# A change to a kernel

A Trainium2 kernel in raw Bass. Each change is traced through the code before it is run; then its result is given, and at the end why.

## The inputs

From the reference program:

~~~python
kernel_name = 'mk_vit_tower_cls_d1_tok_img768_r4_4bf7af'
~~~

The reference program's inputs, by name, type and shape:

~~~text
x: float32 [4, 3, 64, 64]
cls_tok: float32 [1, 1, 192]
L0_tok_W0: float32 [64, 48]
L0_tok_b0: float32 [64]
L0_tok_W1: float32 [64, 192]
L0_tok_b1: float32 [64]
L0_tok_W2: float32 [64, 768]
L0_tok_b2: float32 [64]
L0_tok_Wf: float32 [192, 192]
L0_tok_bf: float32 [192]
L0_tok_idx0: int32 [4096]
L0_tok_idx1: int32 [1024]
L0_tok_idx2: int32 [256]
L0_attn_w_qkv: float32 [192, 576]
L0_attn_w_proj: float32 [192, 192]
L0_attn_b_proj: float32 [192]
L0_ffn_router_w: float32 [192, 8]
L0_ffn_router_b: float32 [8]
L0_ffn_w1: float32 [8, 192, 512]
L0_ffn_w2: float32 [8, 192, 512]
L0_ffn_w3: float32 [8, 512, 192]
~~~

## The kernel

This version passes the check below. Parts that the changes do not touch are left out, as marked.

~~~python
from contextlib import ExitStack
import concourse.bass as bass
from concourse import mybir
ALU = mybir.AluOpType
ACT = mybir.ActivationFunctionType
AX_X = mybir.AxisListType.X
F32 = mybir.dt.float32
F32R = mybir.dt.float32r
HIGH_BITS = -(1 << 12)
BF16 = mybir.dt.bfloat16
I32 = mybir.dt.int32
U32 = mybir.dt.uint32
B = 4
GRID = 64
CH = 3
GP = 16
N = GRID * GRID // GP
S = N + 1
C = 192
KH = C // 2
EMB = 64
H = 8
D = C // H
HG = 4
G = H // HG
HP = 32
GH = HG * D
P = 128
HALVES = N // P
TILES = B * HALVES + 1
CLS = TILES - 1
E = 8
HID = 512
HC = HID // P
ROW = C + 4
REG = (B * S + P - 1) // P * P
SLOTS = (B * S + E * (P - 1)) // P
MIN_SLOTS = (B * S + P - 1) // P
STEPS = 3
assert (MIN_SLOTS - 3) % STEPS == 0
PAD_ROW = E * REG
NO_ROW = 1 << 20
EPS = 1e-5
SCALE = float(D) ** -0.5
G1 = 2
G2 = 8
N1, N2 = N // 4, N // 16
V0, V1, V2 = CH, CH * 4, CH * 16
L0, L1, L2 = GP * V0, GP * V1, GP * V2
GATHERS = GP // G2 + GP // G1 + HALVES * GP
COL1 = GP // G2
COL0 = COL1 + GP // G1
K_ID = 0
K_I1 = K_ID + P
K_MQ = K_I1 + 2 * HALVES * P
K_M8 = K_MQ + HG
K_SEL = K_M8 + G * H
K_E = K_SEL + G * P
K_BASE = K_E + E
K_TRI = K_BASE + E
K_ONE = K_TRI + P
K_J = K_ONE + P
NJ = REG // P
K_LE = K_J + E * NJ
K_S = K_LE + E * E
K_S128 = K_S + SLOTS * E
K_END = K_S128 + SLOTS
def build(nc, pix0, pix1, pix2, idx, lw, wft, lb, bf, cls_tok, wqkv, wproj, bproj, rw, rb, w1, w2, w3,
          consts, interp2, out):
    with ExitStack() as ctx:
        def sb(name, shape, dt=F32):
            return ctx.enter_context(nc.sbuf_tensor(name, shape, dt))
        area = sb("area", [P, 2 * H * HALVES * S])
        def carve(at, *shape):
            n = 1
            for size in shape[1:]:
                n *= size
            names = " ".join("abcd"[:len(shape) - 1])
            sizes = dict(zip("abcd", shape[1:]))
            return area[0:shape[0], at:at + n].rearrange(f"p ({names}) -> p {names}", **sizes), at + n
        def sem(name):
            return ctx.enter_context(nc.semaphore(name))
        scratch = nc.dram_tensor("routed_rows", (PAD_ROW + P, ROW), F32, kind="Internal").ap()
        psum = ctx.enter_context(nc.psum_tensor("psum", [P, 8, 512], F32))
        bank = [psum[:, i, :] for i in range(8)]
        k = sb("k", [P, K_END])
        ident = k[:, K_ID:K_ID + P]
        idx_sb = sb("idx_sb", [P, GATHERS], I32)
        lw_sb, at = carve(0, EMB, L0 + L1 + L2)
        wft_sb, at = carve(at, EMB, 3, C)
        lb_sb = sb("lb_sb", [EMB, 3])
        lb_rep = sb("lb_rep", [EMB, 3, B * N2])
        bf_sb = sb("bf_sb", [1, C])
        wqkv_sb = sb("wqkv_sb", [KH, 2, 3 * C])
        outs = sb("outs", [P, B * G * S])
        ot = outs[:, :].rearrange("p (b g s) -> p b g s", b=B, g=G)
        wv_pad = outs[0:KH, 0:2 * H * HP].rearrange("p (t h d) -> p t h d", t=2, h=H)
        wproj_sb = sb("wproj_sb", [P, G, C])
        bproj_sb = sb("bproj_sb", [P, C])
        rw_sb = sb("rw_sb", [KH, 2, E])
        rb_sb = sb("rb_sb", [P, E])
        w12_sb = sb("w12_sb", [KH, E * 2 * 2 * HID])
        w3_sb = sb("w3_sb", [P, E * HC * C])
        tri_bf = sb("tri_bf", [P, P], BF16)
        one_bf = sb("one_bf", [P, P], BF16)
        px0, at = carve(at, P, HALVES * GP, B * V0)
        px1, at = carve(at, P, GP // G1, B * V1)
        px2, at = carve(at, P, GP // G2, B * V2)
        px0b, at = carve(at, P, B, GP * V0)
        px1b, at = carve(at, P, B, L1 // G1)
        px2b, at = carve(at, P, B, L2 // G2)
        px1t, at = carve(at, L1 // G1, G1, B, N1)
        px2t, at = carve(at, L2 // G2, G2, B, N2)
        c1, at = carve(at, L1 // G1, G1, C)
        c2, at = carve(at, L2 // G2, G2, C)
        tok_l, at = carve(at, P, B, HALVES, P)
        tok_r = sb("tok_r", [P, C])
        f1, at = carve(at, P, 2, C)
        cls_x = sb("cls_x", [B, C])
        stat1 = sb("stat1", [P, TILES, 6])
        mv1 = sb("mv1", [P, TILES, 2])
        half_neg = sb("half_neg", [P, TILES])
        rstd1 = sb("rstd1", [P, TILES])
        xn1, _ = carve(0, P, B, C)
        xn1c = sb("xn1c", [B, C])
        xt1 = sb("xt1", [KH, 2, B, S])
        v_sb = sb("v_sb", [P, B, HALVES, H, HP])
        vcls = sb("vcls", [P, G, B])
        q_sb = sb("q_sb", [GH, S])
        W = S + 1
        parts = sb("parts", [GH, 4, W])
        q_lo, q_hi, k_hi, k_lo = (parts[:, i, 0:n] for i, n in enumerate((N, N, S, S)))
        stack = sb("stack", [3 * D, 2, HG, 2, W])
        q_cls = sb("q_cls", [GH, 2, G, H])
        k_sb = sb("k_sb", [GH, 2, G, S])
        nmax = sb("nmax", [P, H, HALVES])
        den = sb("den", [P, H, HALVES])
# ... lines 138 to 146 left out
        rpt = sb("rpt", [P, 2, S])
        part = sb("part", [P, S])
        rpc = sb("rpc", [P, 2, G, 2])
        rows = sb("rows", [P, TILES, ROW])
# ... lines 151 to 162 left out
        chosen = sb("chosen", [P, TILES, E], BF16)
        place = sb("place", [P, 2, E])
        place2 = sb("place2", [P, 2, E])
        pos = sb("pos", [P, TILES])
        pos_i = sb("pos_i", [P, TILES], I32)
        empty = sb("empty", [P, 1, ROW])
        slot_i = sb("slot_i", [1, 3, SLOTS], I32)
        xs, at = carve(0, P, SLOTS * ROW)
        xs_i = xs[:, :].bitcast(I32)
        xn3, at = carve(at, P, C)
        xt3, at = carve(at, KH, 2, P)
        gate, at = carve(at, P, HID)
        hid, at = carve(at, P, HID)
        hid_t, at = carve(at, P, HC, P)
        o_bf = sb("o_bf", [P, C], BF16)
        y, at = carve(at, P, C)
        y_row = sb("y_row", [P, 1], U32)
        nt, at = carve(at, 1, E * NJ + 6 * E)
        upto, at = carve(at, 1, E * E + E)
        le, at = carve(at, 1, SLOTS * E)
        wle, at = carve(at, 1, SLOTS * E)
        slot_f, at = carve(at, 1, 2, SLOTS)
        slot_g, at = carve(at, 1, SLOTS)
        idx_in, lw_in, wft_in, k_in, int2_in, small_in, wqkv_in, attn_w_in, rout_w_in = (
            sem(n) for n in ("idx_in", "lw_in", "wft_in", "k_in", "int2_in", "small_in", "wqkv_in", "attn_w_in",
                             "rout_w_in"))
        w_in = [sem(f"w{e}_in") for e in range(E)]
        px2_in, px1_in = sem("px2_in"), sem("px1_in")
        px0_in = [sem(f"px0_in{i}") for i in range(HALVES)]
        px2_by_image, px1_by_image, px0_by_image = sem("px2_by_image"), sem("px1_by_image"), sem("px0_by_image")
        prep = sem("prep")
        consts_bf, lb_ready = sem("consts_bf"), sem("lb_ready")
        cw_mm, cw_ev = sem("cw_mm"), sem("cw_ev")
        clsn, cls_t, cls_ev, vcls_mm, vcls_ev = (sem(n) for n in ("clsn", "cls_t", "cls_ev", "vcls_mm", "vcls_ev"))
        px2_t, px2_ev, f2_mm, f2_ev = (sem(n) for n in ("px2_t", "px2_ev", "f2_mm", "f2_ev"))
        px1_t, px1_ev, f1_mm, f1_ev = (sem(n) for n in ("px1_t", "px1_ev", "f1_mm", "f1_ev"))
        px0_t, px0_ev = sem("px0_t"), sem("px0_ev")
        tok_mm, var1_ready, rstd1_ready, xn1_ready = (
            sem(n) for n in ("tok_mm", "var1_ready", "rstd1_ready", "xn1_ready"))
        xt1_t, xt1_ev, v_mm, v_ev = (sem(n) for n in ("xt1_t", "xt1_ev", "v_mm", "v_ev"))
        q_mm, q_in, k_mm, k_ev, qc_ev = (sem(n) for n in ("q_mm", "q_in", "k_mm", "k_ev", "qc_ev"))
        sc_mm, max_ready, exp_ready, p_t, pt_dve, pt_act, pv_mm = (
            sem(n) for n in ("sc_mm", "max_ready", "exp_ready", "p_t", "pt_dve", "pt_act", "pv_mm"))
        csc_mm, cmax_ready, cexp_ready, crp_ready, cp_t, cp_ev = (
            sem(n) for n in ("csc_mm", "cmax_ready", "cexp_ready", "crp_ready", "cp_t", "cp_ev"))
        q_hi_ready, q_lo_ready, k_hi_ready, k_lo_ready, st_in = (
            sem(n) for n in ("q_hi_ready", "q_lo_ready", "k_hi_ready", "k_lo_ready", "st_in"))
        ST = 16 * 3 * HG
        rp_rows_ready, col_ready = sem("rp_rows_ready"), sem("col_ready")
        rp_ready, rp_t, rp_ev, rpc_ready, part_ready, ot_ready = (
            sem(n) for n in ("rp_ready", "rp_t", "rp_ev", "rpc_ready", "part_ready", "ot_ready"))
        proj_mm, h2_ready, var2_ready, rstd2_ready, xn2_ready, xt2_t, xt2_ev = (
            sem(n) for n in ("proj_mm", "h2_ready", "var2_ready", "rstd2_ready", "xn2_ready", "xt2_t", "xt2_ev"))
        lg_mm, lg_ready, ntop_ready, pexp_ready, prob_ready, chosen_ready, rank_mm, place_ready, pos_ready = (
            sem(n) for n in ("lg_mm", "lg_ready", "ntop_ready", "pexp_ready", "prob_ready", "chosen_ready", "rank_mm",
                             "place_ready", "pos_ready"))
        row_ids, empty_ready, empty_out, row_out, cnt_mm, slots_ready = (
            sem(n) for n in ("row_ids", "empty_ready", "empty_out", "row_out", "cnt_mm", "slots_ready"))
        xs_in, xn3_ready, xt3_t, xt3_ev, up_mm, gate_ready, hid_ready, hid_t_t, hid_t_ev, down_mm, obf_ready, y_ready = (
            sem(n) for n in ("xs_in", "xn3_ready", "xt3_t", "xt3_ev", "up_mm", "gate_ready", "hid_ready", "hid_t_t",
                             "hid_t_ev", "down_mm", "obf_ready", "y_ready"))
        y_out, dve_done, h1_ready = (sem(n) for n in ("y_out", "dve_done", "h1_ready"))
        block = ctx.enter_context(nc.Block())
        MISC = (6, 7)
        HEADS = B * H
        PLAN = []
        for b in range(B):
            prev, nxt = b > 0, b + 1 < B
            PLAN += [
                [("k", G * b + 1)] + [("rk", b - 2)] * (b > 1),
                [("f", G * b - 1)] * prev + [("cs", b)],
                [],
                [("q", G * (b + 1))] * nxt + [("pj", b - 1)] * prev,
                [("k", G * (b + 1))] * nxt + [("ct", b)],
                [("f", G * b)],
                [("xr", b - 1)] * prev,
                [("q", G * (b + 1) + 1)] * nxt + [("lg", b - 1)] * prev,
            ]
        PLAN += [[("rk", B - 2)], [("f", G * B - 1)], [],
                 [("pj", B - 1), ("pj", B), ("xr", B - 1), ("lg", B - 1), ("xr", B), ("rk", B - 1), ("lg", B),
                  ("rk", B), ("cn", 0)]]
        TURN_LAG = 2
        VALUES_LAG = 6
        FIRST = [("q", 0), ("k", 0), ("q", 1)]
        SPARE = {task: bank[MISC[i % 2]] for i, task in enumerate(FIRST + sum(PLAN, []))}
        def after_slots(eng, signal, s, each=1):
            if not (isinstance(s, int) and s == 0):
                eng.wait_ge(signal, s * each)
        def used_slots(eng):
            eng.wait_ge(slots_ready, 1)
            return eng.value_load(slot_i[0:1, 2, 0:1], min_val=MIN_SLOTS, max_val=SLOTS)
        def while_used(eng, used, s, step, finish, state=None):
            if s == SLOTS:
                finish(s - 1, state)
                return
            with eng.If(used == s):
                finish(s - 1, state)
            with eng.If(used > s):
                while_used(eng, used, s + 1, step, finish, step(s, state))
        @block.sync
        def _(sp):
            sp.dma_start(idx_sb[:, :], idx).then_inc(idx_in, 16)
            sp.dma_start(lw_sb[:, :], lw).then_inc(lw_in, 16)
            sp.dma_start(wft_sb[:, :, :], wft).then_inc(wft_in, 16)
            sp.dma_start(tok_l[L0:P, :, :, :].rearrange("p b h n -> p (b h n)"), interp2).then_inc(int2_in, 16)
            sp.dma_start(wqkv_sb[:, :, :], wqkv.rearrange("(p t) n -> p t n", t=2)).then_inc(wqkv_in, 16)
            sp.dma_start(wproj_sb[:, :, :], wproj).then_inc(attn_w_in, 16)
            sp.dma_start(rw_sb[:, :, :], rw.rearrange("(p t) n -> p t n", t=2)).then_inc(rout_w_in, 16)
            sp.dma_start(rb_sb[:, :], rb.broadcast_to([P, E])).then_inc(rout_w_in, 16)
            sp.wait_ge(empty_ready, 1)
            sp.wait_ge(px0_in[1], 16 * GP)
            def clear_region(e):
                sp.dma_start(scratch[e * REG:(e + 1) * REG, :].rearrange("(p t) c -> p t c", p=P),
                             empty[:, :, :].broadcast_to([P, REG // P, ROW])).then_inc(empty_out, 16)
            def load_expert(e):
                for i, w in enumerate((w1, w2)):
                    at = (2 * e + i) * 2 * HID
                    sp.dma_start(w12_sb[:, at:at + 2 * HID],
                                 w[e].rearrange("(p t) n -> p (t n)", t=2)).then_inc(w_in[e], 16)
                sp.dma_start(w3_sb[:, e * HC * C:(e + 1) * HC * C],
                             w3[e].rearrange("(p t) n -> p (t n)", t=HC)).then_inc(w_in[e], 16)
            def stack_group(n):
                if n >= 2:
                    sp.wait_ge(sc_mm, HG * (n - 1))
                for signal in (q_hi_ready, q_lo_ready, k_hi_ready, k_lo_ready):
                    sp.wait_ge(signal, n + 1)
                for place, (q, k_) in enumerate(((1, 2), (0, 2), (1, 3))):
                    for h in range(HG):
                        sp.dma_start(stack[place * D:(place + 1) * D, n % 2, h, :, :],
                                     parts[h * D:(h + 1) * D, q:k_ + 1:k_ - q, :]).then_inc(st_in, 16)
            sp.dma_start(scratch[PAD_ROW:PAD_ROW + P, :], empty[:, 0, :]).then_inc(empty_out, 16)
            for n in range(B * G):
                if n < 2:
                    for e in range(n * E // 2, (n + 1) * E // 2):
                        clear_region(e)
                stack_group(n)
                load_expert(n)
            sp.wait_ge(slots_ready, 1)
            sp.wait_ge(row_out, 16 * TILES)
            def load_slot(s):
                first = sp.value_load(slot_i[0:1, 1, bass.ds(s, 1)], min_val=0, max_val=PAD_ROW)
                after_slots(sp, xs_in, s, 16)
                sp.dma_start(xs[:, bass.ds(s * ROW, ROW)], scratch[bass.ds(first, P), :]).then_inc(xs_in, 16)
            load_slot(0)
            with sp.Fori(1, SLOTS) as s:
                load_slot(s)
            sp.wait_ge(xs_in, 16 * SLOTS)
        def tiles(b):
            return (HALVES * b, HALVES, P) if b < B else (CLS, 1, B)
        @block.gpsimd
        def _(pool):
            def gather(dst, src, col, signal):
                pool.indirect_dma_start(
                    out=dst, out_offset=None, in_=src,
                    in_offset=bass.IndirectOffsetOnAxis(ap=idx_sb[:, col:col + 1].bitcast(U32), axis=0),
                ).then_inc(signal, 16)
            def inverse_deviation(dst, var, n, signal):
                pool.tensor_tensor(dst, var, half_neg[:, 0:n][0:dst.shape[0]], ALU.pow).then_inc(signal, 1)
            pool.wait_ge(idx_in, 16)
            for g in range(GP // G2):
                gather(px2[:, g, :], pix2, g, px2_in)
            for g in range(GP // G1):
                gather(px1[:, g, :], pix1, COL1 + g, px1_in)
            pool.wait_ge(prep, 2)
            pool.wait_ge(var1_ready, 1)
            inverse_deviation(rstd1[0:B, CLS:TILES], mv1[0:B, CLS, 1:2], 1, rstd1_ready)
            for g in range(GP):
                gather(px0[:, g, :], pix0, COL0 + g, px0_in[0])
            for g in range(GP):
                if g == 13:
                    pool.wait_ge(var1_ready, 2)
                    inverse_deviation(rstd1[:, 0:B], mv1[:, 0:B, 1], B, rstd1_ready)
                gather(px0[:, GP + g, :], pix0, COL0 + GP + g, px0_in[1])
            pool.iota(rows_i[:, 0:CLS, C + 3], [[S, B], [P, HALVES]], base=1,
                      channel_multiplier=1).then_inc(row_ids, 1)
            pool.iota(rows_i[0:B, CLS, C + 3:C + 4], [[0, 1]], base=0, channel_multiplier=S).then_inc(row_ids, 1)
            pool.wait_ge(var1_ready, 3)
            inverse_deviation(rstd1[:, B:2 * B], mv1[:, B:2 * B, 1], B, rstd1_ready)
            def scatter(t, n):
                pool.indirect_dma_start(
                    out=scratch, out_offset=bass.IndirectOffsetOnAxis(ap=pos_i[0:n, t:t + 1].bitcast(U32), axis=0),
                    in_=rows[0:n, t, :], in_offset=None).then_inc(row_out, 16)
            def row_deviations(b):
                pool.wait_ge(var2_ready, b + 1)
                t, n, m = tiles(b)
                inverse_deviation(rows[0:m, t:t + n, C + 1], vare[0:m, t:t + n], n, rstd2_ready)
            def send_rows(b):
                t, n, m = tiles(b)
                pool.wait_ge(pos_ready, b + 1)
                pool.wait_ge(rstd2_ready, b + 1)
                pool.wait_ge(row_ids, 2)
                if b == 0:
                    pool.wait_ge(empty_out, 16 * (E + 1))
                for i in range(n):
                    scatter(t + i, m)
            def low_part(n, dst, src, high, high_ready, signal):
                pool.wait_ge(high_ready, n + 1)
                if n:
                    pool.wait_ge(st_in, ST * n)
                pool.tensor_tensor(dst, src, high, ALU.subtract).then_inc(signal, 1)
            def low_queries(n):
                low_part(n, q_lo, q_sb[:, 0:N], q_hi, q_hi_ready, q_lo_ready)
            def low_keys(n):
                b, g = divmod(n, G)
                low_part(n, k_lo, k_sb[:, b % 2, g, :], k_hi, k_hi_ready, k_lo_ready)
            work = {"q": low_queries, "k": low_keys, "pj": row_deviations, "rk": send_rows}
            for kind, n in FIRST + sum(PLAN, []):
                if kind in work:
                    work[kind](n)
            def slot_out(s, _=None):
                pool.wait_ge(y_ready, s + 1)
                pool.indirect_dma_start(out=out, out_offset=bass.IndirectOffsetOnAxis(ap=y_row[:, 0:1], axis=0),
                                        in_=y[:, :], in_offset=None, bounds_check=B * S - 1,
                                        oob_is_err=False).then_inc(y_out, 16)
            used = used_slots(pool)
            for s in range(MIN_SLOTS):
                slot_out(s)
            while_used(pool, used, MIN_SLOTS, slot_out, lambda s, _: pool.wait_ge(y_out, 16 * (s + 1)))
        def probs_in(eng, hh):
            eng.wait_ge(pt_dve, (hh + 2) // 2)
            if hh >= 1:
                eng.wait_ge(pt_act, (hh + 1) // 2)
        @block.tensor
        def _(pe):
            def mm(dst, lhs, rhs, first, last):
                return pe.matmul(dst, lhs, rhs, start=first, stop=last)
            def keep_warm(n):
                for _ in range(n):
                    mm(bank[5][:, :], ident, k[:, 0:512], True, True)
            pe.wait_ge(lw_in, 16)
            pe.wait_ge(wft_in, 16)
            rounds = [[(0, L0, 0)], [(L0 + (L1 // G1) * g, L1 // G1, 1) for g in range(G1)]]
            rounds += [[(L0 + L1 + (L2 // G2) * g, L2 // G2, 2) for g in (j, j + 1)] for j in range(0, G2, 2)]
            for r, work in enumerate(rounds):
                if r >= 2:
                    pe.wait_ge(cw_ev, r - 1)
                for i, (at, m, level) in enumerate(work):
                    last = mm(bank[MISC[r % 2]][0:m, i * C:(i + 1) * C], lw_sb[:, at:at + m], wft_sb[:, level, :],
                              True, True)
                last.then_inc(cw_mm, 1)
# ... lines 403 to 442 left out
            for half in range(HALVES):
# ... lines 444 to 460 left out
                for b in range(B + 1):
                    n = half * B + b
                    if b < B:
                        pe.wait_ge(xn1_ready, n + 1)
                        if n >= 2:
                            pe.wait_ge(xt1_ev, n - 1)
                        for t in range(2):
                            last = pe.transpose(bank[MISC[b % 2]][0:KH, t * P:(t + 1) * P], xn1[:, b, t:C:2], ident)
                        last.then_inc(xt1_t, 1)
                    if b == 0:
                        continue
                    b, n = b - 1, n - 1
                    pe.wait_ge(xt1_ev, n + 1)
                    if n >= 2:
                        pe.wait_ge(v_ev, n - 1)
                    for t in range(2):
                        last = mm(bank[4 + b % 2][:, 0:C], xt1[:, t, b, half * P:(half + 1) * P],
                                  wqkv_sb[:, t, 2 * C:3 * C], t == 0, t == 1)
                    last.then_inc(v_mm, 1)
            def queries_or_keys(kind, n, dst):
                b, g = divmod(n, G)
                at = (0 if kind == "q" else C) + g * GH
                for t in range(2):
                    last = mm(dst[0:GH, 0:S], wqkv_sb[:, t, at:at + GH], xt1[:, t, b, :], t == 0, t == 1)
                last.then_inc(q_mm if kind == "q" else k_mm, 1)
            def class_scores(b, dst):
                pe.wait_ge(qc_ev, G * (b + 1))
                pe.wait_ge(k_ev, G * (b + 1))
                for g in range(G):
                    last = mm(dst[0:H, 0:S], q_cls[:, b % 2, g, :], k_sb[:, b % 2, g, :], g == 0, g == G - 1)
                last.then_inc(csc_mm, 1)
            def class_turn(b, dst):
                pe.wait_ge(crp_ready, b + 1)
                for i in range(HALVES):
                    pe.transpose(dst[:, i * H:(i + 1) * H], probs_c[:, i * P:(i + 1) * P], ident[0:H, 0:H])
                for g in range(G):
                    last = mm(dst[:, 32 + 2 * g:34 + 2 * g], k[0:H, K_SEL + g * P:K_SEL + (g + 1) * P], rp_c[:, :],
                              True, True)
                last.then_inc(cp_t, 1)
            def scores(hh):
                b, h = divmod(hh, H)
                if h % HG == 0:
                    pe.wait_ge(st_in, ST * (hh // HG + 1))
                if hh >= 2:
                    pe.wait_ge(exp_ready, 2 * (hh - 1))
                for i in range(HALVES):
                    last = mm(bank[2 * (hh % 2) + i][:, 0:S + 1],
                              stack[:, hh // HG % 2, h % HG, 0, i * P:(i + 1) * P].bitcast(F32R),
                              stack[:, hh // HG % 2, h % HG, 1, :].bitcast(F32R), True, True)
                last.then_inc(sc_mm, 1)
            def turn_probs(hh):
                h = hh % H
                pe.wait_ge(exp_ready, 2 * (hh + 1))
                if hh:
                    probs_in(pe, hh - 1)
                for i in range(HALVES):
                    for j in range(HALVES):
                        last = pe.transpose(bank[5][:, (j * HALVES + i) * P:(j * HALVES + i + 1) * P],
                                            probs[:, h, i, j * P:(j + 1) * P], ident)
                last.then_inc(p_t, 1)
            def values(n):
                b, g = divmod(n, G)
                probs_in(pe, HG * (n + 1) - 1)
                if g == 0:
                    pe.wait_ge(col_ready, b + 1)
                if n:
                    pe.wait_ge(part_ready, n)
                for j in range(HALVES):
                    for q in range(HG):
                        h = g * HG + q
                        last = mm(bank[4][q * HP:(q + 1) * HP, 0:S], v_sb[:, b, j, h, :], pt[:, h, j, :],
                                  j == 0, j == HALVES - 1)
                last.then_inc(pv_mm, 1)
            def factors(n, dst):
                pe.wait_ge(rp_rows_ready, n + 1)
                for w in range(2):
                    for i in range(HALVES):
                        at = (w * HALVES + i) * P
                        last = pe.transpose(dst[:, at:at + P], rp_rows[:, w, i, :], ident)
                last.then_inc(rp_t, 1)
            def project(b, dst):
                if b < B:
                    pe.wait_ge(ot_ready, G * (b + 1))
                n = HALVES if b < B else 1
                for i in range(n):
                    for g in range(G):
                        lhs, m = (ot[:, b, g, i * P:(i + 1) * P], P) if b < B else (ot[:, :, g, N], B)
                        last = mm(dst[0:m, i * C:(i + 1) * C], lhs, wproj_sb[:, g, :], g == 0, g == G - 1)
                last.then_inc(proj_mm, 1)
            def turn_rows(b, dst):
                _, n, m = tiles(b)
                pe.wait_ge(xn2_ready, b + 1)
                for i in range(n):
                    for t in range(2):
                        last = pe.transpose(dst[0:KH, (i * 2 + t) * P:(i * 2 + t) * P + m], xn2[0:m, i, t:C:2],
                                            ident[0:m, 0:m])
                last.then_inc(xt2_t, 1)
            def route(b, dst):
                _, n, m = tiles(b)
                pe.wait_ge(xt2_ev, b + 1)
                for i in range(n):
                    for t in range(2):
                        last = mm(dst[0:m, i * E:(i + 1) * E], xt2[:, i, t, 0:m], rw_sb[:, t, :], t == 0, t == 1)
                last.then_inc(lg_mm, 1)
            def rank(b, dst):
                t0, n, m = tiles(b)
                pe.wait_ge(chosen_ready, b + 1)
                for i in range(n):
                    for before in range(t0 + i):
                        mm(dst[0:m, i * E:(i + 1) * E], one_bf[:, 0:m], chosen[:, before, :], before == 0, False)
                    last = mm(dst[0:m, i * E:(i + 1) * E], tri_bf[0:m, 0:m], chosen[0:m, t0 + i, :], t0 + i == 0, True)
                last.then_inc(rank_mm, 1)
            def count(_, dst):
                for t in range(TILES):
                    m = P if t < CLS else B
                    last = mm(dst[0:1, 0:E], one_bf[0:m, 0:1], chosen[0:m, t, :], t == 0, t == TILES - 1)
                last.then_inc(cnt_mm, 1)
            work = {
                "q": (lambda n, dst: queries_or_keys("q", n, dst), q_in), "k": (lambda n, dst: queries_or_keys("k", n, dst), k_ev),
                "cs": (class_scores, cexp_ready), "ct": (class_turn, cp_ev), "f": (factors, rp_ev),
                "pj": (project, h2_ready), "xr": (turn_rows, xt2_ev), "lg": (route, lg_ready), "rk": (rank, place_ready),
                "cn": (count, slots_ready),
            }
            last_turns = []
            def spare(kind, n):
                if len(last_turns) >= 2:
                    before, m = last_turns[-2]
                    pe.wait_ge(work[before][1], m + 1)
                last_turns.append((kind, n))
                work[kind][0](n, SPARE[kind, n])
            pe.wait_ge(rout_w_in, 16 * 2)
            pe.wait_ge(attn_w_in, 16 * 2)
            pe.wait_ge(consts_bf, 2)
            pe.wait_ge(v_ev, 2 * B)
            for task in FIRST:
                spare(*task)
            for hh in range(len(PLAN)):
# ... lines 598 to 606 left out
            def slot_turn(s):
                pe.wait_ge(xn3_ready, s + 1)
                for t in range(2):
                    last = pe.transpose(bank[2][0:KH, t * P:(t + 1) * P], xn3[:, t:C:2], ident)
                last.then_inc(xt3_t, 1)
            def expert_of(s):
                return pe.value_load(slot_i[0:1, 0, bass.ds(s, 1)], min_val=0, max_val=E - 1)
            def slot_up(s, e):
                pe.wait_ge(xt3_ev, s + 1)
                for i in range(2):
                    for t in range(2):
                        last = mm(bank[i][:, :], xt3[:, t, :],
                                  w12_sb[:, bass.ds(e * (4 * HID) + (i * 2 + t) * HID, HID)], t == 0, t == 1)
                last.then_inc(up_mm, 1)
            def slot_down(s, e):
                pe.wait_ge(hid_t_ev, s + 1)
                after_slots(pe, obf_ready, s)
                for c in range(HC):
                    last = mm(bank[4][:, 0:C], hid_t[:, c, :], w3_sb[:, bass.ds(e * (HC * C) + c * C, C)],
                              c == 0, c == HC - 1)
                last.then_inc(down_mm, 1)
            def slot_turn_hidden(s):
                pe.wait_ge(hid_ready, s + 1)
                for c in range(HC):
                    last = pe.transpose(bank[3][:, c * P:(c + 1) * P], hid[:, c:HID:HC], ident)
                last.then_inc(hid_t_t, 1)
# ... lines 633 to 635 left out
            def slot_step(s, experts):
                before, e = experts
                slot_up(s, e)
                if not isinstance(s, int) or s + 1 < SLOTS:
                    slot_turn(s + 1)
                slot_down(s - 1, before)
                following = e, (expert_of(s + 1) if not isinstance(s, int) or s + 1 < SLOTS else e)
                slot_turn_hidden(s)
                return following
# ... lines 645 to 658 left out
        def _(act):
# ... lines 660 to 664 left out
            def copy(dst, src):
                return act.activation(dst, src, ACT.Copy)
# ... lines 667 to 680 left out
            def rows_turned(half, b):
                act.wait_ge(xt1_t, half * B + b + 1)
                copy(xt1[:, :, b, half * P:(half + 1) * P],
                     bank[MISC[b % 2]][0:KH, 0:2 * P].rearrange("p (t n) -> p t n", t=2)).then_inc(xt1_ev, 1)
            def values_made(half, b):
                act.wait_ge(v_mm, half * B + b + 1)
                copy(v_sb[:, b, half, :, 0:D],
                     bank[4 + b % 2][:, 0:C].rearrange("p (h d) -> p h d", h=H)).then_inc(v_ev, 1)
# ... lines 689 to 694 left out
            def queries(n, src):
                act.wait_ge(q_mm, n + 1)
                if n:
                    act.wait_ge(q_lo_ready, n)
                    act.wait_ge(qc_ev, n)
                act.activation(q_sb[:, :], src[0:GH, 0:S], ACT.Copy, scale=SCALE).then_inc(q_in, 1)
            def exps(hh):
                h = hh % H
                act.wait_ge(max_ready, hh + 1)
                if hh >= H:
                    act.wait_ge(p_t, hh - H + 1)
                    act.wait_ge(rp_ready, hh // HG - 1)
                for i in range(HALVES):
                    act.activation(probs[:, h, i, :], bank[2 * (hh % 2) + i][:, 0:S], ACT.Exp,
                                   bias=nmax[:, h, i:i + 1], accum_out=den[:, h, i:i + 1]).then_inc(exp_ready, 1)
            def turned_probs(hh):
                h = hh % H
                act.wait_ge(p_t, hh + 1)
                if hh >= H:
                    act.wait_ge(pv_mm, hh // HG - G + 1)
                copy(pt[:, h, :, 0:N], bank[5][:, :].rearrange("p (j n) -> p j n", j=2)).then_inc(pt_act, 1)
            def class_exps(b, src):
                act.wait_ge(cmax_ready, b + 1)
                if b:
                    act.wait_ge(cp_t, b)
                act.activation(probs_c[:, :], src[0:H, 0:S], ACT.Exp, bias=nmax_c[:, :],
                               accum_out=den_c[:, :]).then_inc(cexp_ready, 1)
            def factors(n, src):
                act.wait_ge(rp_t, n + 1)
                if n:
                    act.wait_ge(ot_ready, n)
                copy(rpt[:, :, 0:N], src[:, :].rearrange("p (w n) -> p w n", w=2)).then_inc(rp_ev, 1)
            def turned_rows(b, src):
                _, n, m = tiles(b)
                act.wait_ge(xt2_t, b + 1)
                if b:
                    act.wait_ge(lg_mm, b)
                src = src[0:KH, :].rearrange("p (i t n) -> p i t n", i=2, t=2)
                copy(xt2[:, 0:n, :, 0:m], src[:, 0:n, :, 0:m]).then_inc(xt2_ev, 1)
            def route_exps(b, _):
                _, n, m = tiles(b)
                act.wait_ge(ntop_ready, b + 1)
                if b:
                    act.wait_ge(prob_ready, b)
                for i in range(n):
                    act.activation(prob_e[0:m, i, :], logits[0:m, i, :], ACT.Exp, bias=ntop[0:m, i:i + 1],
                                   accum_out=prob_s[0:m, i:i + 1]).then_inc(pexp_ready, 1)
            work = {"q": queries, "cs": class_exps, "f": factors, "xr": turned_rows, "rk": route_exps}
            def tasks(plan):
                for kind, n in plan:
                    if kind in work:
                        work[kind](n, SPARE[kind, n])
            act.wait_ge(k_in, 16)
            tasks(FIRST)
            for hh in range(len(PLAN)):
                if hh < HEADS:
# ... lines 751 to 754 left out
            def slot_turned(s):
                act.wait_ge(xt3_t, s + 1)
                copy(xt3[:, :, :], bank[2][0:KH, 0:2 * P].rearrange("p (t n) -> p t n", t=2)).then_inc(xt3_ev, 1)
            def slot_gate(s):
                act.wait_ge(up_mm, s + 1)
                act.activation(gate[:, :], bank[0][:, :], ACT.Silu).then_inc(gate_ready, 1)
            def slot_result(s):
                act.wait_ge(down_mm, s + 1)
                after_slots(act, y_ready, s)
                copy(o_bf[:, :], bank[4][:, 0:C]).then_inc(obf_ready, 1)
            def slot_turned_hidden(s):
                act.wait_ge(hid_t_t, s + 1)
                copy(hid_t[:, :, :], bank[3][:, :].rearrange("p (c n) -> p c n", c=HC)).then_inc(hid_t_ev, 1)
# ... lines 768 to 772 left out
            def slot_step(s, _=None):
                slot_gate(s)
                if not isinstance(s, int) or s + 1 < SLOTS:
                    slot_turned(s + 1)
                slot_result(s - 1)
                slot_turned_hidden(s)
# ... lines 779 to 785 left out
        def _(dve):
            done = [0]
            def then(ins):
                done[0] += 1
                ins.then_inc(dve_done, 1)
                dve.wait_ge(dve_done, done[0])
            dve.memset(tok_r[:, :], 0.0).then_inc(prep, 1)
            then(dve.memset(parts[:, :, :], 0.0))
            dve.memset(half_neg[:, :], -0.5).then_inc(prep, 1)
            then(dve.memset(empty[:, :, :], 0.0))
# ... lines 796 to 808 left out
            def residual(tile, m, src):
                dve.tensor_tensor(h1[0:m, tile, :], src, bproj_sb[0:m, :], ALU.add).then_inc(h1_ready, 1)
            def plus_eps(t, n, m):
                dve.tensor_scalar(mv1[0:m, t:t + n, 1], mv1[0:m, t:t + n, 1], EPS, None, ALU.add).then_inc(var1_ready, 1)
            def by_image(dst, src, signal):
                dve.tensor_copy(dst.rearrange("p b (g v) -> p g b v", g=src.shape[1]),
                                src.rearrange("p g (b v) -> p g b v", b=B)).then_inc(signal, 1)
            def turned(dst, groups, rows_n, wait, signal):
                dve.wait_ge(wait, 1)
                dve.tensor_copy(dst.rearrange("p g b m -> p b g m"),
                                bank[5][0:rows_n, :].rearrange("p (b g m) -> p b g m", b=B, g=groups)).then_inc(signal, 1)
            residual(CLS, B, cls_x[:, :])
            then(dve.bn_stats(stat1[0:B, CLS, :], cls_x[:, :]))
# ... lines 822 to 828 left out
            dve.wait_ge(vcls_mm, 1)
            dve.tensor_copy(vcls[:, :, :], bank[4][:, 0:G * B].rearrange("p (g b) -> p g b", g=G)).then_inc(vcls_ev, 1)
            dve.wait_ge(px2_in, 16 * (GP // G2))
            by_image(px2b[:, :, :], px2[:, :, :], px2_by_image)
            turned(px2t[:, :, :, :], G2, L2 // G2, px2_t, px2_ev)
            dve.wait_ge(px1_in, 16 * (GP // G1))
            by_image(px1b[:, :, :], px1[:, :, :], px1_by_image)
            turned(px1t[:, :, :, :], G1, L1 // G1, px1_t, px1_ev)
            for half in range(HALVES):
                dve.wait_ge(px0_in[half], 16 * GP)
                if half:
                    dve.wait_ge(px0_t, half)
                by_image(px0b[:, :, :], px0[:, half * GP:(half + 1) * GP, :], px0_by_image)
                dve.wait_ge(px0_t, half + 1)
                dve.tensor_copy(tok_l[0:L0, :, half, :],
                                bank[5][0:L0, :].rearrange("p (b n) -> p b n", b=B)).then_inc(px0_ev, 1)
                for b in range(B):
                    dve.wait_ge(tok_mm, half * B + b + 1)
                    last = dve.bn_stats(stat1[:, half * B + b, :], bank[b][:, 0:C])
                then(last)
                for b in range(B):
                    last = dve.bn_aggr(mv1[:, half * B + b, :], stat1[:, half * B + b, :])
                then(last)
                plus_eps(half * B, B, P)
                for b in range(B):
                    residual(HALVES * b + half, P, bank[b][:, 0:C])
                dve.wait_ge(rstd1_ready, half + 2)
                for b in range(B):
                    t = half * B + b
                    if half:
                        dve.wait_ge(xt1_t, b + 1)
                    dve.tensor_scalar(xn1[:, b, :], bank[b][:, 0:C], mv1[:, t, 0:1], rstd1[:, t:t + 1], ALU.subtract,
                                      ALU.mult).then_inc(xn1_ready, 1)
            def class_query(n, _):
                b, g = divmod(n, G)
                dve.wait_ge(q_in, n + 1)
                if b >= 2:
                    dve.wait_ge(csc_mm, b - 1)
                dve.tensor_scalar(q_cls[:, b % 2, g, :], k[0:GH, K_M8 + g * H:K_M8 + (g + 1) * H], q_sb[:, N:S],
                                  None, ALU.mult).then_inc(qc_ev, 1)
                if n:
                    dve.wait_ge(st_in, ST * n)
                dve.tensor_scalar(q_hi.bitcast(I32), q_sb[:, 0:N].bitcast(I32), HIGH_BITS, None,
                                  ALU.bitwise_and).then_inc(q_hi_ready, 1)
            def keys(n, src):
                b, g = divmod(n, G)
                dve.wait_ge(k_mm, n + 1)
                if b >= 2:
                    dve.wait_ge(csc_mm, b - 1)
                if n:
                    dve.wait_ge(st_in, ST * n)
                dve.tensor_copy(k_sb[:, b % 2, g, :], src[0:GH, 0:S]).then_inc(k_ev, 1)
                dve.wait_ge(k_ev, n + 1)
                dve.tensor_scalar(k_hi.bitcast(I32), k_sb[:, b % 2, g, :].bitcast(I32), HIGH_BITS, None,
                                  ALU.bitwise_and).then_inc(k_hi_ready, 1)
            def class_max(b, src):
                dve.wait_ge(csc_mm, b + 1)
                if b:
                    dve.wait_ge(cexp_ready, b)
                dve.tensor_reduce(nmax_c[:, :], src[0:H, 0:S], AX_X, ALU.max, negate=True).then_inc(cmax_ready, 1)
            def class_factors(b):
                dve.wait_ge(cexp_ready, b + 1)
                if b:
                    dve.wait_ge(cp_t, b)
                then(dve.reciprocal(rp_c[:, 0:1], den_c[:, :]))
                dve.tensor_scalar(rp_c[:, 1:2], probs_c[:, N:S], rp_c[:, 0:1], None, ALU.mult).then_inc(crp_ready, 1)
            def class_turned(b, src):
                dve.wait_ge(cp_t, b + 1)
                dve.tensor_copy(rpc[:, b % 2, :, :],
                                src[:, 32:32 + 2 * G].rearrange("p (g w) -> p g w", g=G)).then_inc(rpc_ready, 1)
                if b:
                    dve.wait_ge(col_ready, b)
                dve.tensor_copy(col[:, :, :], src[:, 0:HALVES * H].rearrange("p (j h) -> p j h", j=HALVES))\
                   .then_inc(cp_ev, 1)
            def class_columns(b):
                dve.wait_ge(cp_ev, b + 1)
                if b:
                    dve.wait_ge(pv_mm, G * b)
                dve.tensor_copy(pt[:, :, :, N].rearrange("p h j -> p j h"), col[:, :, :]).then_inc(col_ready, 1)
            def maxes(hh):
                h = hh % H
                dve.wait_ge(sc_mm, hh + 1)
                if hh >= H:
                    dve.wait_ge(exp_ready, 2 * (hh - H + 1))
                at = 2 * (hh % 2)
                dve.tensor_reduce(nmax[:, h, :], psum[:, at:at + HALVES, 0:S], AX_X, ALU.max, negate=True)\
                   .then_inc(max_ready, 1)
            def turned_probs(hh):
                h = hh % H
                dve.wait_ge(p_t, hh + 1)
                if hh >= H:
                    dve.wait_ge(pv_mm, hh // HG - G + 1)
                dve.tensor_copy(pt[:, h, :, 0:N], bank[5][:, :].rearrange("p (j n) -> p j n", j=2)).then_inc(pt_dve, 1)
# ... lines 922 to 934 left out
            def finish_group(n):
                b, g = divmod(n, G)
                dve.wait_ge(rp_ev, n + 1)
                dve.wait_ge(rpc_ready, b + 1)
                then(dve.tensor_copy(rpt[:, :, N], rpc[:, b % 2, g, :]))
                dve.wait_ge(pv_mm, n + 1)
                if n:
                    dve.wait_ge(ot_ready, n)
                dve.tensor_tensor(part[:, :], bank[4][:, 0:S], rpt[:, 0, :], ALU.mult).then_inc(part_ready, 1)
                dve.wait_ge(part_ready, n + 1)
                dve.scalar_tensor_tensor(out=ot[:, b, g, :], in0=rpt[:, 1, :], scalar=vcls[:, g, b:b + 1],
                                         in1=part[:, :], op0=ALU.mult, op1=ALU.add).then_inc(ot_ready, 1)
            def second_residual(b, src):
                t, n, m = tiles(b)
# ... lines 949 to 960 left out
            def second_norm(b):
                t, n, m = tiles(b)
                dve.wait_ge(rstd2_ready, b + 1)
                if b:
                    dve.wait_ge(xt2_t, b)
                for i in range(n):
                    last = dve.tensor_scalar(xn2[0:m, i, :], rows[0:m, t + i, 0:C], rows[0:m, t + i, C:C + 1],
                                             rows[0:m, t + i, C + 1:C + 2], ALU.subtract, ALU.mult)
                last.then_inc(xn2_ready, 1)
# ... lines 970 to 988 left out
            def place_rows(b, src):
                t, n, m = tiles(b)
                dve.wait_ge(rank_mm, b + 1)
                dve.tensor_tensor(place[0:m, 0:n, :], src[0:m, 0:n * E].rearrange("p (i e) -> p i e", i=n),
                                  k[0:m, K_BASE:K_BASE + E].unsqueeze(1).broadcast_to([m, n, E]),
                                  ALU.add).then_inc(place_ready, 1)
                dve.wait_ge(place_ready, b + 1)
                then(dve.tensor_tensor(place2[0:m, 0:n, :], place[0:m, 0:n, :], chosen[0:m, t:t + n, :], ALU.mult))
                then(dve.tensor_reduce(pos[0:m, t:t + n], place2[0:m, 0:n, :], AX_X, ALU.add))
                dve.wait_ge(pexp_ready, min(HALVES * (b + 1), TILES))
                dve.reciprocal(rows[0:m, t:t + n, C + 2], prob_s[0:m, 0:n]).then_inc(prob_ready, 1)
                dve.tensor_copy(pos_i[0:m, t:t + n], pos[0:m, t:t + n]).then_inc(pos_ready, 1)
            def fill_slots(_, src):
                dve.wait_ge(cnt_mm, 1)
                one = k[0:1, :]
                def grid(at, a, c):
                    return one[:, at:at + a * c].rearrange("p (a c) -> p a c", a=a)
# ... lines 1006 to 1024 left out
                dve.tensor_scalar(slot_i[:, 1, :], slot_g[:, :], float(PAD_ROW), None, ALU.min).then_inc(slots_ready, 1)
            work = {"q": class_query, "k": keys, "cs": class_max, "ct": class_turned,
                    "pj": second_residual, "lg": choose, "rk": place_rows, "cn": fill_slots}
            dve.wait_ge(rout_w_in, 16 * 2)
            for kind, n in FIRST:
                work[kind](n, SPARE[kind, n])
            for hh in range(len(PLAN)):
                if hh < HEADS:
                    maxes(hh)
                for kind, n in PLAN[hh + 1] if hh < HEADS else []:
                    if kind == "ct":
                        class_factors(n)
                if TURN_LAG <= hh < HEADS + TURN_LAG and hh % 2 == 0:
# ... lines 1038 to 1044 left out
                if H < hh < HEADS and hh % H == 5:
                    second_norm(hh // H - 1)
                for kind, n in PLAN[hh]:
                    if kind == "xr" and hh > HEADS:
                        second_norm(n)
                    if kind in work:
                        work[kind](n, SPARE[kind, n])
            def slot_norm(s):
                dve.wait_ge(xs_in, (s + 1) * 16)
                after_slots(dve, xt3_t, s)
                dve.tensor_scalar(xn3[:, :], xs[:, bass.ds(s * ROW, C)], xs[:, bass.ds(s * ROW + C, 1)],
                                  xs[:, bass.ds(s * ROW + C + 1, 1)], ALU.subtract, ALU.mult).then_inc(xn3_ready, 1)
            def slot_hidden(s):
                dve.wait_ge(gate_ready, s + 1)
                after_slots(dve, hid_t_t, s)
                dve.tensor_tensor(hid[:, :], gate[:, :], bank[1][:, :], ALU.mult).then_inc(hid_ready, 1)
            def slot_rows(s):
                dve.wait_ge(obf_ready, s + 1)
                after_slots(dve, y_out, s, 16)
                dve.tensor_copy(y_row[:, :], xs_i[:, bass.ds(s * ROW + C + 3, 1)])
                dve.scalar_tensor_tensor(out=y[:, :], in0=o_bf[:, :], scalar=xs[:, bass.ds(s * ROW + C + 2, 1)],
                                         in1=xs[:, bass.ds(s * ROW, C)], op0=ALU.mult, op1=ALU.add)\
                   .then_inc(y_ready, 1)
# ... lines 1068 to 1071 left out
            def slot_step(s, _=None):
                if not isinstance(s, int) or s + 1 < SLOTS:
                    slot_norm(s + 1)
                slot_hidden(s)
                slot_rows(s - 1)
# ... lines 1077 to 1082 left out
def shape_constants():
# ... lines 1084 to 1087 left out
    def interpolation(m):
        at = np.clip((np.arange(N) + 0.5) * (m / N) - 0.5, 0.0, m - 1)
        lo = np.floor(at).astype(int)
        w = np.zeros((m, N), np.float32)
        np.add.at(w, (lo, np.arange(N)), 1.0 - (at - lo))
        np.add.at(w, (np.minimum(lo + 1, m - 1), np.arange(N)), at - lo)
        return w
# ... lines 1095 to 1108 left out
    k[0, K_J:K_J + E * NJ] = np.tile(np.arange(NJ) * P, E)
# ... lines 1110 to 1116 left out
def kernel(x, cls_tok, L0_tok_W0, L0_tok_b0, L0_tok_W1, L0_tok_b1, L0_tok_W2, L0_tok_b2, L0_tok_Wf, L0_tok_bf,
# ... lines 1118 to 1123 left out
    def patches(p):
        n = GRID // p
        t = x.reshape(B, CH, n, p, n, p).transpose(2, 4, 0, 3, 5, 1)
        return t.reshape(n * n, B * p * p * CH)
# ... lines 1128 to 1136 left out
    arrays = {
        "pix0": patches(1), "pix1": patches(2), "pix2": patches(4), "idx": idx,
        "lw": np.concatenate([np.asarray(a) for a in (L0_tok_W0, L0_tok_W1, L0_tok_W2)], axis=1),
        "wft": np.asarray(L0_tok_Wf).reshape(C, 3, EMB).transpose(2, 1, 0),
        "lb": np.stack([np.asarray(a) for a in (L0_tok_b0, L0_tok_b1, L0_tok_b2)], axis=1),
        "bf": np.asarray(L0_tok_bf).reshape(1, C), "cls_tok": np.asarray(cls_tok).reshape(1, C),
        "wqkv": L0_attn_w_qkv, "wproj": wproj.reshape(P, G, C),
# ... lines 1144 to 1149 left out
    args = [nc.dram_tensor(name, a.shape, mybir.dt.from_np(a.dtype), kind="ExternalInput").ap()
            for name, a in arrays.items()]
    out = nc.dram_tensor("out", (B * S, C), F32, kind="ExternalOutput").ap()
# ... lines 1153 to 1156 left out
~~~

## The check

Each version is built for the chip and then run in the instruction-level simulator with its race detector on. The run must end, and the outputs must be finite and agree with the reference within bounds. A version can fail by a data race, a semaphore race, a deadlock, NaN or inf, wrong values, a read of memory that it has not written, or a refusal by the build. The simulator fills memory that was never written with NaN and refuses most reads of bytes that still belong to an earlier tile.

## Change 1, to the kernel above

~~~diff
--- before.py
+++ after.py
@@ -81,6 +81,7 @@
         def sem(name):
             return ctx.enter_context(nc.semaphore(name))
         scratch = nc.dram_tensor("routed_rows", (PAD_ROW + P, ROW), F32, kind="Internal").ap()
+        part_rows = nc.dram_tensor("part_rows", (2, GH, 4, S + 1), F32, kind="Internal").ap()
         psum = ctx.enter_context(nc.psum_tensor("psum", [P, 8, 512], F32))
         bank = [psum[:, i, :] for i in range(8)]
         k = sb("k", [P, K_END])
@@ -207,7 +208,8 @@
             sem(n) for n in ("csc_mm", "cmax_ready", "cexp_ready", "crp_ready", "cp_t", "cp_ev"))
         q_hi_ready, q_lo_ready, k_hi_ready, k_lo_ready, st_in = (
             sem(n) for n in ("q_hi_ready", "q_lo_ready", "k_hi_ready", "k_lo_ready", "st_in"))
-        ST = 16 * 3 * HG
+        parts_out = sem("parts_out")
+        ST = 16 * 3 * 2
         rp_rows_ready, col_ready = sem("rp_rows_ready"), sem("col_ready")
         rp_ready, rp_t, rp_ev, rpc_ready, part_ready, ot_ready = (
             sem(n) for n in ("rp_ready", "rp_t", "rp_ev", "rpc_ready", "part_ready", "ot_ready"))
@@ -229,21 +231,21 @@
         for b in range(B):
             prev, nxt = b > 0, b + 1 < B
             PLAN += [
-                [("k", G * b + 1)] + [("rk", b - 2)] * (b > 1),
-                [("f", G * b - 1)] * prev + [("cs", b)],
+                [("rk", b - 2)] * (b > 1),
+                [("f", G * b - 1)] * prev + [("q", G * (b + 1))] * nxt,
+                [("k", G * (b + 1))] * nxt + [("ct", b)],
+                [("pj", b - 1)] * prev,
                 [],
-                [("q", G * (b + 1))] * nxt + [("pj", b - 1)] * prev,
-                [("k", G * (b + 1))] * nxt + [("ct", b)],
-                [("f", G * b)],
-                [("xr", b - 1)] * prev,
-                [("q", G * (b + 1) + 1)] * nxt + [("lg", b - 1)] * prev,
+                [("f", G * b)] + [("q", G * (b + 1) + 1)] * nxt,
+                [("k", G * (b + 1) + 1)] * nxt + [("xr", b - 1)] * prev,
+                [("cs", b + 1)] * nxt + [("lg", b - 1)] * prev,
             ]
         PLAN += [[("rk", B - 2)], [("f", G * B - 1)], [],
                  [("pj", B - 1), ("pj", B), ("xr", B - 1), ("lg", B - 1), ("xr", B), ("rk", B - 1), ("lg", B),
                   ("rk", B), ("cn", 0)]]
         TURN_LAG = 2
         VALUES_LAG = 6
-        FIRST = [("q", 0), ("k", 0), ("q", 1)]
+        FIRST = [(kind, g) for g in range(G) for kind in ("q", "k")] + [("cs", 0)]
         SPARE = {task: bank[MISC[i % 2]] for i, task in enumerate(FIRST + sum(PLAN, []))}
         def after_slots(eng, signal, s, each=1):
             if not (isinstance(s, int) and s == 0):
@@ -282,14 +284,17 @@
                 sp.dma_start(w3_sb[:, e * HC * C:(e + 1) * HC * C],
                              w3[e].rearrange("(p t) n -> p (t n)", t=HC)).then_inc(w_in[e], 16)
             def stack_group(n):
+                for signal in (q_hi_ready, q_lo_ready, k_hi_ready, k_lo_ready):
+                    sp.wait_ge(signal, n + 1)
+                sp.dma_start(part_rows[n % 2, :, :, :], parts[:, :, :]).then_inc(parts_out, 16)
+                sp.wait_ge(parts_out, 16 * (n + 1))
                 if n >= 2:
                     sp.wait_ge(sc_mm, HG * (n - 1))
-                for signal in (q_hi_ready, q_lo_ready, k_hi_ready, k_lo_ready):
-                    sp.wait_ge(signal, n + 1)
+                by_feature = part_rows[n % 2, :, :, :].rearrange("(h d) p w -> d h p w", h=HG)
                 for place, (q, k_) in enumerate(((1, 2), (0, 2), (1, 3))):
-                    for h in range(HG):
-                        sp.dma_start(stack[place * D:(place + 1) * D, n % 2, h, :, :],
-                                     parts[h * D:(h + 1) * D, q:k_ + 1:k_ - q, :]).then_inc(st_in, 16)
+                    for i, part in enumerate((q, k_)):
+                        sp.dma_start(stack[place * D:(place + 1) * D, n % 2, :, i, :],
+                                     by_feature[:, :, part, :]).then_inc(st_in, 16)
             sp.dma_start(scratch[PAD_ROW:PAD_ROW + P, :], empty[:, 0, :]).then_inc(empty_out, 16)
             for n in range(B * G):
                 if n < 2:
@@ -358,7 +363,7 @@
             def low_part(n, dst, src, high, high_ready, signal):
                 pool.wait_ge(high_ready, n + 1)
                 if n:
-                    pool.wait_ge(st_in, ST * n)
+                    pool.wait_ge(parts_out, 16 * n)
                 pool.tensor_tensor(dst, src, high, ALU.subtract).then_inc(signal, 1)
             def low_queries(n):
                 low_part(n, q_lo, q_sb[:, 0:N], q_hi, q_hi_ready, q_lo_ready)
@@ -867,7 +872,7 @@
                 dve.tensor_scalar(q_cls[:, b % 2, g, :], k[0:GH, K_M8 + g * H:K_M8 + (g + 1) * H], q_sb[:, N:S],
                                   None, ALU.mult).then_inc(qc_ev, 1)
                 if n:
-                    dve.wait_ge(st_in, ST * n)
+                    dve.wait_ge(parts_out, 16 * n)
                 dve.tensor_scalar(q_hi.bitcast(I32), q_sb[:, 0:N].bitcast(I32), HIGH_BITS, None,
                                   ALU.bitwise_and).then_inc(q_hi_ready, 1)
             def keys(n, src):
@@ -876,7 +881,7 @@
                 if b >= 2:
                     dve.wait_ge(csc_mm, b - 1)
                 if n:
-                    dve.wait_ge(st_in, ST * n)
+                    dve.wait_ge(parts_out, 16 * n)
                 dve.tensor_copy(k_sb[:, b % 2, g, :], src[0:GH, 0:S]).then_inc(k_ev, 1)
                 dve.wait_ge(k_ev, n + 1)
                 dve.tensor_scalar(k_hi.bitcast(I32), k_sb[:, b % 2, g, :].bitcast(I32), HIGH_BITS, None,
~~~

### Trace

1. The diff, in order.
- New DRAM tensor `part_rows`, `(2, GH, 4, S + 1)`.
- New semaphore `parts_out`; `ST` goes from 192 to 96.
- `PLAN`: the q, k, cs and ct tasks move. `FIRST` becomes q0, k0, q1, k1, cs0. Banks 6 and 7 are dealt out again through `SPARE`.
- `stack_group`: one store of `parts` to `part_rows[n % 2]`, a wait, then six loads into `stack`. The `sc_mm` wait moves behind the store.
- Pool `low_part`: `st_in, ST * n` becomes `parts_out, 16 * n`.
- DVE `class_query` and `keys`: the same replacement.

2. Shapes of the new DMAs. GH = 4 * 24 = 96, and W = S + 1 = 258. The store copies [96, 4, 258] to DRAM of the same shape. The view `"(h d) p w -> d h p w"` is [24, 4, 4, 258]; fixing `part` leaves [24, 4, 258]. The destination `stack[place*24:(place+1)*24, n%2, :, i, :]` is also [24, 4, 258], with its partitions in dim 0. Both sides are F32 and the innermost runs are contiguous. These are legal on the SP queue.

3. Contents. Formerly the slice `q:k_+1:k_-q` took (1,2), (0,2), (1,3), with q in index 0 and k in index 1. The new inner loop puts part q at i = 0 and part k_ at i = 1. For h, rows h*24+d of `parts` reach partition d of head h, as before. Six loads of 16 make 96, which equals `16 * 3 * 2`.

4. Is any of `parts` unwritten when the whole of it is stored? `then(dve.memset(parts[:, :, :], 0.0))` covers all of it before any q_hi. The store waits for all four signals at n+1. Every byte is written, and the DRAM rows are written in full before the loads, which wait `parts_out >= 16*(n+1)`.

5. Overwriting `parts`. Writers for n wait `parts_out >= 16*n`. At most one store is outstanding, since store n needs signals that themselves need 16*n. So that count can be met only by completed stores, and the store's reads of `parts` are over.

6. Overwriting `part_rows[n % 2]`: store n must follow the loads of group n-2, yet the `sc_mm` wait now stands behind the store. For n = 2, SP first waits `q_hi_ready >= 3`. On DVE q2 is in PLAN[1], after `maxes(1)`, which waits `sc_mm >= 2`; `scores(0)` waited `st_in >= 96`. For n = 3, q3 is in PLAN[5], after `maxes(5)`; `scores(4)` waited 192. For n = 7, q7 is in PLAN[21], and `scores(20)` waited 576. The order holds as long as the `st_in` counts really mean those groups. That has to be examined next.

7. What do the `st_in` counts mean? PE `scores(0)` waits `st_in >= ST * 1` = 96, intended as group 0's six loads. Formerly DVE and Pool would not write any part of group 1 until `st_in >= ST`, so group 1's loads were issued only after group 0 had completed. All three of those waits have been removed. Question: does anything else order group 1's loads after group 0's completion?

8. Run SP by hand. For n = 0: four `clear_region` DMAs; signals >= 1, store, `parts_out >= 16`, six loads (96 to come on `st_in`), then the three DMAs of `load_expert(0)` with no wait. For n = 1: four `clear_region` DMAs; signals >= 2; store; `parts_out >= 32`; no `sc_mm` wait since n < 2; six more loads on `st_in`. SP never waits on `st_in`.

9. Do the signals at 2 carry such an order? `q_hi_ready` 2 comes from `class_query(1)`, now in FIRST: it waits `q_in >= 2` and `parts_out >= 16`. `k_hi_ready` 2 comes from `keys(1)`, also in FIRST: `k_mm >= 2`, `parts_out >= 16`. `q_lo_ready` and `k_lo_ready` wait on the high parts and `parts_out >= 16`. ACT `queries(1)` waits `q_lo_ready` and `qc_ev`. PE's projections in FIRST precede `scores(0)` and wait no `st_in`. No chain passes through a wait on `st_in`.

10. Could the queue supply it? The Trainium skill's page "DMA: Bandwidth & Descriptors" says completion is not FIFO per issuing engine, and that two DMAs in flight sharing a semaphore let a later one's early increments fill an earlier count. It also says an increment is strongly ordered behind earlier writes of the same SDMA engine, so the 16-engine store between the groups may help on silicon. That is an argument about engine placement, not a wait in the program. The kernel elsewhere uses one semaphore per overlapping load: `w_in[e]`, `px0_in[half]`, and `load_slot` waits `xs_in` before each reuse.

11. Group 0 can thus lack some increments while group 1 supplies them, so `st_in >= 96` can be met by different sets. A middle trip, n = 4: SP waits `sc_mm >= 12`, which rests on `st_in >= 288`, groups 0 to 2. The wait of `scores(12)` is 384, for group 3, whose loads nothing has waited for when group 4's are issued. At the last, n = 7: `sc_mm >= 24` covers groups 0 to 5, while group 6 may still be open. The fault repeats throughout. A resulting early read of `stack` would be a data race, but it follows from this ambiguous wait.

12. Remaining: the plan. `class_scores(1)` in PLAN[7] needs `k_ev >= 4`; k3 is in PLAN[6]. `class_exps(1)` waits `cp_t >= 1`, from ct0 in PLAN[2]. `class_factors(0)` runs at hh 1 after cexp 1, from cs0 in FIRST. `keys(4)` waits `csc_mm >= 1`, already met. `stack_group(2)` needs `sc_mm >= 4`, reached from group 0 alone. No cycle shows. The place of `class_columns` is in omitted lines.

13. Banks: `spare` waits for the consumer of the task two back, and `SPARE` alternates over the same list, so banks 6 and 7 are guarded. `k_sb` reuse at n+4 is behind `parts_out`, hence behind `k_lo_ready`. `q_sb` is guarded by `q_lo_ready` and `qc_ev`.

14. Weighing. Addressing, counts and plan hold. What remains is that `st_in` has lost the waits that kept its groups apart. This is first met at `scores(0)` waiting 96 with group 1's loads free to be in flight, before any dependent data access. The forecast is a semaphore race; the doubt is whether the checker credits the SP queue with an order.

Verdict before the run: it fails with a semaphore race (chance of passing: 21 in 100).

### Result

The version failed with a semaphore race.

~~~text
SemaphoreRace: SP (I-92) increments semaphore 174:st_in from 96 to 112 and is not ordered after PE (I-788)'s wait for it >= 96, which can be met by SP (I-73) (incremented it to 16), SP (I-74) (incremented it to 32), SP (I-75) (incremented it to 48), SP (I-76) (incremented it to 64), SP (I-77) (incremented it to 80), SP (I-78) (incremented it to 96) and also by SP (I-74) (incremented it to 32), SP (I-75) (incremented it to 48), SP (I-76) (incremented it to 64), SP (I-77) (incremented it to 80), SP (I-78) (incremented it to 96) and this update: on hardware the wait may pass after either.
~~~

## Trying a fix

Steps 7 to 9 found this. I-73 to I-78 are group 0's six loads, 6 * 16 = 96; I-92, taking `st_in` to 112, is group 1's first; I-788 is the wait of `scores(0)`. The repair can order each group's loads behind the previous group's completion: a wait on SP suffices, leaving `parts` released early.

~~~diff
--- before.py
+++ after.py
@@ -291,4 +291,6 @@
                 if n >= 2:
                     sp.wait_ge(sc_mm, HG * (n - 1))
+                if n:
+                    sp.wait_ge(st_in, ST * n)
                 by_feature = part_rows[n % 2, :, :, :].rearrange("(h d) p w -> d h p w", h=HG)
                 for place, (q, k_) in enumerate(((1, 2), (0, 2), (1, 3))):
~~~

Group n's increments now follow all `ST * n` earlier ones, so a wait for 96, 192 and so on has one possible set. The same wait orders the store of group n behind the loads of group n-2 from its half of `part_rows`. SP waits only for loads already issued, so it adds no cycle. The remaining risk is a second fault in the moved plan, whose left-out lines place `class_columns` and the group work. Chance of passing: 88 in 100.

The patched version passed the check.

The run confirms that the patched version passes; it was not run on a chip. The patch cures the fault: SP issues group n's loads only after all `ST * n` earlier increments. It gives up the overlap between loads of neighbouring groups, and from n = 1 on SP issues `load_expert(n)` only after the new wait. The early release of `parts` stays. One semaphore for each half of `stack` would be another place to mend. The doubt over left-out plan lines brought no failure.

## Why change 1 failed

The rule is in the message and in the Trainium skill's page "DMA: Bandwidth & Descriptors": two DMAs in flight on one semaphore can fill each other's count. In the passing kernel `dve.wait_ge(st_in, ST * n)` and Pool's like wait kept group n's parts, and so its loads, behind the completion of the groups before it.

On a chip. The full store and its wait between the groups narrow the window, and strongly ordered increments may close it if the store runs on every engine that the loads use; no run on a chip is shown, so harm there stays unclear.

The trace in hindsight. The forecast before the run was right. Steps 7 to 9 decided it and hold, as do the counts of step 11. The result settles step 14's doubt for these loads: the checker credits the SP queue with no order between their increments of `st_in`. Step 10 is loose where it names one semaphore per overlapping load: `w_in[e]` carries three loads and `px0_in[half]` sixteen gathers, so each serves a batch that is waited for as a whole. Step 6 was left resting on what the `st_in` counts mean. In the patched version, SP's wait in group n-1 covers the loads up to group n-2, so the store of group n follows them directly. Step 12 leaves `class_columns` to omitted lines.

To carry over. When a change replaces waits on a DMA semaphore by waits on an earlier stage, check whether those waits also kept successive batches on that semaphore apart; if they did, and some wait still counts the earlier batches alone, order the next batch's increments after that wait or after the increments it counts, or give each batch that can be in flight its own semaphore.
